# A change to a kernel

A Trainium2 kernel in raw Bass. Each change is traced through the code before it is run; then its result is given, and at the end why.

## The inputs

From the reference program:

~~~python
kernel_name = 'mk_macaron_d1_jaxref_r8_f5e803'
_drawn_inputs = setup_inputs
def setup_inputs(seed: int=0):
    np.random.seed(seed)
    _w = jnp.asarray
    def _L0_attn_setup():
        import jax, jax.numpy as jnp
        import numpy as np
        NUM_HEADS = 16
        EPS = float(jnp.finfo(jnp.float32).eps)
        def rms_norm(x, w):
            ms = jnp.mean(x * x, axis=-1, keepdims=True)
            return x * jax.lax.rsqrt(ms + EPS) * w
        key = jax.random.key(seed)
        k = jax.random.split(key, 5)
        B, N, D = (4, 256, 128)
        Dh = D // NUM_HEADS
        return {'x': jax.random.normal(k[0], (B, N, D), dtype=jnp.float32), 'Wq': jax.random.normal(k[1], (D, D), dtype=jnp.float32) * 0.02, 'Wk': jax.random.normal(k[2], (D, D), dtype=jnp.float32) * 0.02, 'Wv': jax.random.normal(k[3], (D, D), dtype=jnp.float32) * 0.02, 'Wo': jax.random.normal(k[4], (D, D), dtype=jnp.float32) * 0.02, 'qn_w': jnp.ones((Dh,), dtype=jnp.float32), 'kn_w': jnp.ones((Dh,), dtype=jnp.float32)}
    _L0_attn_in = _L0_attn_setup()
    def _L0_ffn_setup():
        import jax, jax.numpy as jnp
        import numpy as np
        K = 2
        key = jax.random.key(seed)
        ks = jax.random.split(key, 7)
        B, S, D, E = (2, 256, 128, 8)
        H = 4 * D
        sd = 1.0 / np.sqrt(D)
        sh = 1.0 / np.sqrt(H)
        return {'x': jax.random.normal(ks[0], (B, S, D), jnp.float32), 'Wr': jax.random.normal(ks[1], (D, E), jnp.float32) * sd, 'br': jax.random.normal(ks[2], (E,), jnp.float32) * sd, 'W1': jax.random.normal(ks[3], (E, D, H), jnp.float32) * sd, 'b1': jax.random.normal(ks[4], (E, H), jnp.float32) * sd, 'W2': jax.random.normal(ks[5], (E, H, D), jnp.float32) * sh, 'b2': jax.random.normal(ks[6], (E, D), jnp.float32) * sh}
    _L0_ffn_in = _L0_ffn_setup()
    _d = {'L0_attn_x': _L0_attn_in['x'], 'L0_attn_Wq': _L0_attn_in['Wq'], 'L0_attn_Wk': _L0_attn_in['Wk'], 'L0_attn_Wv': _L0_attn_in['Wv'], 'L0_attn_Wo': _L0_attn_in['Wo'], 'L0_attn_qn_w': _L0_attn_in['qn_w'], 'L0_attn_kn_w': _L0_attn_in['kn_w'], 'L0_ffn_Wr': _L0_ffn_in['Wr'], 'L0_ffn_br': _L0_ffn_in['br'], 'L0_ffn_W1': _L0_ffn_in['W1'], 'L0_ffn_b1': _L0_ffn_in['b1'], 'L0_ffn_W2': _L0_ffn_in['W2'], 'L0_ffn_b2': _L0_ffn_in['b2']}
    _x0 = _d['L0_attn_x']
    _d['L0_attn_x'] = jax.random.normal(jax.random.fold_in(jax.random.key(seed), 1), (4, 1024, 128), dtype=_x0.dtype)
    del _x0
    return _d
def setup_inputs(seed=0):
    import zlib
    import numpy as np
    out = dict(_drawn_inputs(seed))
    spreads = {'L0_attn_qn_w': (1.0, 0.6), 'L0_attn_kn_w': (1.0, 0.6)}
    factors = {'L0_attn_Wq': 5.068, 'L0_attn_Wk': 4.381, 'L0_attn_Wv': 3.987, 'L0_attn_Wo': 4.207}
    for name, (base, spread) in spreads.items():
        noise = np.random.default_rng([zlib.crc32(name.encode()), seed]).standard_normal(out[name].shape)
        drawn = base * np.exp(spread * noise) if base else spread * noise
        out[name] = jnp.asarray(drawn.astype(out[name].dtype))
    for name, factor in factors.items():
        out[name] = (out[name] * factor).astype(out[name].dtype)
    return out
~~~

## The kernel

This version passes the check below. Parts that the changes do not touch are left out, as marked.

~~~python
from contextlib import ExitStack
import concourse.bass as bass
from concourse import mybir
F32 = mybir.dt.float32
F16 = mybir.dt.float16
I32 = mybir.dt.int32
ALU = mybir.AluOpType
ACT = mybir.ActivationFunctionType
AX = mybir.AxisListType
P = 128
BATCH, N, D = 4, 1024, 128
E, HID = 8, 512
HC = HID // P
TILES = BATCH * N // P
SIZES = ((4, 8, 8, 12), (16, 8, 8))
GROUPS = max(len(sizes) for sizes in SIZES)
PIECES = 3
GT = max(max(sizes) for sizes in SIZES)
ST = 256
SUB = ST // P
FULL = 2 * TILES * P // ST
NST = FULL + E - 1
ENDS = tuple(tuple(max(0, 2 * sum(sizes[:g + 1]) * P // ST - (E - 1)) for g in range(len(sizes) - 1)) + (NST,)
             for sizes in SIZES)
LEVELS = ((8, 16), (16, 24))
CAP = BATCH * N + ST
ROWS = E * CAP + (NST - FULL) * ST
DUMMY = E * CAP // ST - FULL
# ... lines 29 to 40 left out
XD = D + 2
NOROW = 1 << 20
BIG = 3e38
class Group:
    def __init__(self, f, g):
        self.f, self.g, self.ph = f, g, len(SIZES[0]) * f + g
# ... lines 47 to 50 left out
        self.plan = PIECES * f + self.pieces
# ... lines 52 to 55 left out
        self.quads = range((f * TILES + self.start) // 4, (f * TILES + self.start + self.tiles) // 4)
        self.cols = slice(self.start, self.start + self.tiles)
        self.scattered = 16 * 2 * sum(SIZES[i][g] for i in range(f + 1))
        self.at = self.start if f == 0 and g < 2 else 0
STAGE = [[Group(f, g) for g in range(len(SIZES[f]))] for f in range(2)]
FIRST, SECOND = STAGE
PHASES = FIRST + SECOND
def whole(f, t):
# ... lines 64 to 66 left out
    if t < far:
        return 2 * far * P // ST + E - 1 + max(0, STAGE[f][-1].start - far)
# ... lines 69 to 71 left out
HEADS = 16
DH = D // HEADS
SCALE = DH ** -0.5
EPS_RMS = 1.1920928955078125e-07
BT = N // P
QUADS = HEADS // 4
SLOTS = 4
KROWS = SLOTS * DH
# ... lines 80 to 82 left out
VW = 16
# ... lines 84 to 90 left out
class Plan:
    def __init__(self, blocks, bank, after=None, apart=()):
        self.blocks = blocks
        keys = list(after.event) if after else []
        self.bank = dict(after.bank) if after else {}
        keys += [(kind, n) for block in blocks for kind, n, step in block if step is not None]
        self.event = {key: i for i, key in enumerate(keys)}
        for i, key in enumerate(keys):
            self.bank.setdefault(key, bank(i, *key))
        self.apart = {key: i + 1 for i, key in enumerate(key for key in keys if key in apart)}
        self.emptied = {key: i + 1 for i, key in enumerate(key for key in keys if key not in apart)}
        self.former = {}
        last = {}
        for key in keys:
            self.former[key] = last.get(self.bank[key])
            last[self.bank[key]] = key
def turned(t):
    return [("turn_qk", t, 0)]
def project(b):
    items = []
# ... lines 111 to 121 stand in the diff
def combines(tiles):
    return [("combine", t, None) for t in tiles]
def norm(q, kind="norm"):
    return [(kind, (q, part), None) for part in range(4)]
def rsqrt_of(first, last):
    return [("rsqrt", (first, last, part), None) for part in range(4)]
def first_batch():
    blocks = [combines(range(4)), norm(0)]
    blocks.append(combines((4, 5)) + [("turn_x", 0, 0), ("qkv", 0, 1)])
    blocks.append(combines((6, 7)) + [("qkv", 1, 0), ("turn_x", 2, 1), ("sums", 0, None), ("sums", 1, None)])
    blocks.append(norm(1) + [("qkv", 2, 0), ("qkv", 3, 1)])
    blocks.append([("turn_x", 4, 0), ("sums", 2, None), ("sums", 3, None), ("qkv", 4, 1)])
    blocks.append([("qkv", 5, 0), ("turn_x", 6, 1), ("sums", 4, None), ("sums", 5, None)])
    blocks.append([("qkv", 6, 0), ("qkv", 7, 1), ("sums", 6, None), ("sums", 7, None)])
    blocks.append(rsqrt_of(0, BT) + [("split", 0, None)])
    blocks.append([("split", 1, None), ("turn_qk", 0, 0), ("turn_qk", 1, 1)])
    blocks.append([("split", 2, None), ("turn_qk", 2, 1), ("split", 3, None)])
    blocks.append([("turn_qk", 3, 0), ("split", 4, None), ("turn_qk", 4, 1)])
    return [[] for _ in range(NST - len(blocks))] + blocks
def pick(ph):
    return [("pick", (ph, k), None) for k in range(2)]
def routing(ph):
    quads = PHASES[ph].quads
    items = [("r_turn", quads[0], 0)]
    for q in quads:
        items += [("r_turn", q + 1, 0)] * (q + 1 in quads) + [("router", q, 0)]
    return items + pick(ph) + [("count", ph, 0), ("place", ph, None)]
def fast_plan():
    plan = [[]]
    r, A, B = SECOND[0].quads[0], SECOND[0].ph, SECOND[1].ph
# ... lines 152 to 155 left out
    for K in range(NB + 4):
# ... lines 157 to 203 left out
        if K == 21:
            items.append(("router", r, 7))
        if K == 22:
            items.append(("r_turn", r + 1, 7))
        if K == 23:
            items = items[:1] + [("router", r + 1, 1)] + items[1:]
        if K == 24:
            items = items[:1] + [("r_turn", r + 2, 1)] + items[1:2] + [("router", r + 2, 3)] + items[2:]
        if K == 25:
            items = items[:1] + [("r_turn", r + 3, 1)] + items[1:2] + [("router", r + 3, 3)] + items[2:3] + pick(A)[:1] + items[3:] + pick(A)[1:]
            items += [("count", A, 7), ("place", A, None)]
        if K == 27:
            items.append(("plan", A, None))
        if K == 28:
            items.append(("r_turn", r + 4, 7))
        if K == 29:
            items = items[:2] + [("assign", A, None), ("router", r + 4, 3)] + items[2:] + [("r_turn", r + 5, 6)]
        if K == 30:
            items = items[:1] + [("router", r + 5, 1)] + items[1:2] + pick(B)[:1] + items[2:] + pick(B)[1:]
            items += [("count", B, 7), ("place", B, None)]
        if K >= NB:
            n = K - 4
            turn_o = [(kind, m, 0) for kind, m, _ in turn_o]
            items = evac + turn_o + [("turn_a", n, 0)] * (K == NB) + [("turn_a", n + 1, 0)] * (n + 1 < NB) + [("wo", n, 0)]
        steps = [step for _, _, step in items if step is not None]
        assert steps == sorted(steps), (K, items)
        plan.append(items)
    return plan
def general_plan():
    plan = []
    for b in range(BATCH):
# ... lines 235 to 241 left out
        for G in SECOND[:2]:
            if b == (G.start + G.tiles) // BT:
                items += [x for n in G.quads for x in norm(n - TILES // 4, "rnorm")] + routing(G.ph)
                if G is SECOND[0]:
                    items += [("plan", G.ph, None), ("assign", G.ph, None)]
        plan.append(items)
    plan[-1] += norm(SECOND[2].quads[0] - TILES // 4, "rnorm")
    return plan
def routes():
    def turn(quads):
        return [("r_turn", n, 0) for n in quads]
    def router(quads):
        return [("router", n, 0) for n in quads]
    def places(G):
        return [("count", G.ph, 0), ("place", G.ph, None)]
# ... lines 257 to 269 stand in the diff
               places(SECOND[2]), plan(SECOND[2])[:1], [], plan(SECOND[2])[1:], [],
               [("gates", SECOND[0].ph, None), ("gates", SECOND[1].ph, None)], [], [], [], [("gates", SECOND[2].ph, None)]]]
    for f in range(2):
        beside[f] += [[] for _ in range(NST - len(beside[f]))]
    for t in range(CLOSED):
        beside[1][29 + t // 3 if t < 16 else 35 + (t - 16) // 2].append(("close", t, None))
    return blocks + beside[0] + beside[1], beside, ahead
PREFIX = Plan(first_batch(), lambda i, kind, n: 7)
FAST = Plan(fast_plan(), lambda i, kind, n: 6 + i % 2 if kind in ("turn_a", "wo") and n >= NB - 4 else 7, PREFIX)
GENERAL = Plan(general_plan(), lambda i, kind, n: 6 + i % 2, PREFIX)
_blocks, BESIDE, _ahead = routes()
STARTING = sum(step is not None for block in _blocks[:_ahead] for _, _, step in block)
TURNS = [("r_turn", n) for n in range(TILES // 4)]
ROUTES = Plan(_blocks, lambda i, kind, n: 7 if i >= STARTING else i % 4, apart=TURNS)
class Link:
    def __init__(self, eng, sem, at=0):
        self.eng, self.sem, self.at = eng, sem, at
# ... lines 287 to 290 left out
def build(nc, x_in, wq, wk, wv, wo, qn, kn, wr, br, w1, b1, w2, b2, out):
    xs_dram = nc.dram_tensor("sorted_x", [ROWS, XD], F32).ap()
    y_dram = nc.dram_tensor("chosen_y", [2 * TILES * P, D], F32).ap()
    with ExitStack() as ctx:
        def sb(name, shape, dt=F32):
            return ctx.enter_context(nc.sbuf_tensor(name, shape, dt))
        def sem(name):
            return ctx.enter_context(nc.semaphore(name))
        psum = ctx.enter_context(nc.psum_tensor("psum", [P, 8, 512], F32))
        bank = [psum[:, i, :] for i in range(8)]
        ident = sb("ident", [P, P])
        ones = sb("ones", [P, P])
        before = sb("before", [P, P])
# ... lines 304 to 312 left out
        zeros = sb("zeros", [P, SUB, XD])
# ... lines 314 to 321 left out
        w_rows = sb("w_rows", [P, 4, D])
        w8 = sb("w8", [P, 3, DH])
        ident_h = sb("ident_h", [P, P], F16)
        wview = [w[:, :].rearrange("p (e s) -> p e s", e=E) for w in weights]
        X = sb("X", [P, TILES, D])
# ... lines 327 to 356 left out
        gate = [sb(f"gate{k}", [P, TILES]) for k in range(2)]
# ... lines 358 to 381 left out
        xst = carve([P, 2, ST])
        wbuf = carve([P, 2, WSTEP])
        hid = carve([P, 2, HC, ST])
        yt = carve([P, 2, ST])
# ... lines 386 to 397 left out
        V = sb("V", [P, 2, BT, HEADS, VW])
# ... lines 399 to 401 left out
        ss = sb("ss", [P, BT, 2 * HEADS])
        rs = sb("rs", [P, BT, 2 * HEADS])
        rst = sb("rst", [P, BT, 2 * HEADS])
        qh = sb("qh", [P, 2, 2 * D])
        stack = sb("stack", [P, 2, 2, HEADS, SLOTS, DH], F16)
# ... lines 407 to 421 left out
        g_v = arena[:, 2624:2624 + BT * 4 * VW].rearrange("p (c r v) -> p c r v", c=BT, r=4)
# ... lines 423 to 447 left out
        w_turned = sem("w_turned")
        w_copied = sem("w_copied")
        a_loaded = sem("a_loaded")
        w_again = sem("w_again")
        x_loaded = [sem(f"x_loaded{g}") for g in range(TILES // 4)]
        r_loaded = sem("r_loaded")
        w_loaded = sem("w_loaded")
        b_loaded = sem("b_loaded")
        spare_in = sem("spare_in")
# ... lines 457 to 462 stand in the diff
        bias_in = sem("bias_in")
        xn_ready = sem("xn_ready")
        scaled = sem("scaled")
        xn_act = sem("xn_act")
        turns_read = sem("turns_read")
        diff_ready = sem("diff_ready")
        gate_exp = sem("gate_exp")
        r_full = sem("r_full")
        r_read = sem("r_read")
        picks = sem("picks")
        routed = sem("routed")
        scattered = [sem(f"scattered{g}") for g in range(GROUPS)]
# ... lines 475 to 490 left out
        def full(pl):
            return r_full if pl is ROUTES else aux_full
        def freed(pl, key):
            if key in pl.apart:
                return turns_read, pl.apart[key]
            return (r_read if pl is ROUTES else aux_read), pl.emptied[key]
        def turned_rows(n):
            if any(n in G.quads for G in SECOND[:2]):
                return own[:, 4 * (n % 2):4 * (n % 2) + 4, :].rearrange("p s d -> p (s d)")
            return xt[:, n % 2, :]
        block = ctx.enter_context(nc.Block())
# ... lines 502 to 508 left out
        @block.sync
        def _(sp):
# ... lines 511 to 522 left out
            sp.dma_start(br_sb[:, :], br.rearrange("(a e) -> a e", a=1).to_broadcast([P, E])).then_inc(r_loaded, 16)
            sp.wait_ge(consts, 1)
# ... lines 525 to 528 left out
            for i, w in enumerate((wq, wk, wv, wo)):
                sp.dma_start(w_rows[:, i, :], w).then_inc(a_loaded, 16)
            for i, w in enumerate((qn, kn)):
                sp.dma_start(w8[:, i, :], w.rearrange("(a d) -> a d", a=1).to_broadcast([P, DH]))\
                    .then_inc(a_loaded, 16)
            load_weights(0, w_loaded)
            def part(dram, at):
                return dram[bass.ds(at, ST), :].rearrange("(j p) d -> p j d", p=P)
            blank = zeros[:, :, :]
            for i in range(NST - FULL):
                sp.dma_start(part(xs_dram, E * CAP + i * ST), blank).then_inc(spare_in, 16)
            def experts(f):
                def load(n):
                    N = f * NST + n
                    for G in STAGE[f]:
                        if n == G.first:
                            if G.pieces:
                                sp.wait_ge(planned, G.plan)
                            sp.wait_ge(scattered[G.g], G.scattered)
# ... lines 548 to 552 left out
                    at = sp.value_load(r_at[0:1, n:n + 1], min_val=0, max_val=ROWS - ST)
# ... lines 554 to 564 left out
                def blank_ends():
                    sp.wait_ge(planned, STAGE[f][-1].plan)
                    for e in range(E):
                        at = sp.value_load(fill_at[0:1, e:e + 1], min_val=0, max_val=E * CAP - ST)
# ... lines 569 to 597 left out
        @block.gpsimd
        def _(pool):
            link = Link(pool, pool_link)
            link(pool.memset(zeros[:, :, :], 0.0))
            pool.memset(zeros[:, :, D], float(NOROW)).then_inc(consts, 1)
            link(pool.memset(ident[:, :], 0.0))
            pool.affine_select(out=ident[:, :], in_=ident[:, :], compare_op=ALU.not_equal, fill=1.0, base=0,
                               pattern=[[-1, P]], channel_multiplier=1).then_inc(consts, 1)
            link(pool.memset(before[:, :], 0.0))
            pool.affine_select(out=before[:, :], in_=before[:, :], compare_op=ALU.is_ge, fill=1.0, base=0,
                               pattern=[[-1, P]], channel_multiplier=1).then_inc(consts, 1)
            pool.iota(erow_i[:, :], pattern=[[-1, E]], base=E, channel_multiplier=0)
            pool.iota(ecap_i[:, :], pattern=[[CAP, E]], base=0, channel_multiplier=0)
            pool.iota(etile_i[:, :], pattern=[[0, PIECES], [CAP // ST, E]], base=0, channel_multiplier=0)
# ... lines 612 to 620 left out
            pool.memset(ones[:, :], 1.0).then_inc(consts, 1)
            def scatter(G):
                pool.wait_ge(routed, G.ph + 1)
                for i in range(G.start, G.start + G.tiles):
                    for k in range(2):
                        pool.indirect_dma_start(xs_dram, bass.IndirectOffsetOnAxis(ap=dest[:, k, i:i + 1], axis=0),
                                                XN[:, i, :], None).then_inc(scattered[G.g], 16)
            def send(f, n):
                N = f * NST + n
# ... lines 630 to 639 left out
            def normalise(t, alink):
                heads = qh[:, t % 2, :].rearrange("p (h d) -> p h d", d=DH)
                keys = heads[:, HEADS:, :]
# ... lines 643 to 645 left out
                alink(pool.tensor_tensor(heads, qk[:, t % BT, :].rearrange("p (h d) -> p h d", d=DH),
                                         rs[:, t % BT, :].unsqueeze(2).to_broadcast([P, 2 * HEADS, DH]), ALU.mult))
                pool.tensor_tensor(keys, keys, w8[:, 2, :].unsqueeze(1).to_broadcast([P, HEADS, DH]), ALU.mult)\
                    .then_inc(normalised, 1)
            def beside(items, pl, alink):
                for kind, n, _ in items:
                    if kind == "sums":
                        square(pl, n)
                    elif kind == "split":
                        normalise(n, alink)
                    elif kind == "place":
                        scatter(PHASES[n])
# ... lines 658 to 665 stand in the diff
            for n, items in enumerate(PREFIX.blocks):
                if items:
                    for sent in range(sent, sent_by(n)):
                        send(0, sent)
                    sent = sent_by(n)
                    beside(items, PREFIX, link)
            for n in range(sent, NST):
                send(0, n)
            branch(pool, lambda pl: attend(pl, Link(pool, pool_alink)))
            for n in range(SOON):
                send(1, n)
            scatter(SECOND[2])
            for n in range(SOON, NST):
                send(1, n)
        @block.vector
        def _(dve):
# ... lines 682 to 693 left out
            def layer_norm(tiles, ready, link=link, parts=range(4)):
                n = len(tiles)
                if 0 in parts:
                    for i, t in enumerate(tiles):
                        last = dve.bn_stats(stats[:, i, :], X[:, t, :])
                    link(last)
                    for i in range(n):
                        last = dve.bn_aggr(mv[:, i, :], stats[:, i, :])
                    link(last)
# ... lines 703 to 710 left out
            def wide(ap):
                return ap.unsqueeze(2).to_broadcast([P, ap.shape[1], E])
            def norm_routed(f, tiles, link, parts=range(4)):
                if f and 0 in parts:
                    for G in FIRST:
                        dve.wait_ge(scattered[G.g], 32 * G.tiles)
                layer_norm(tiles, xn_ready, link, parts)
            def pick(ph, k, link):
                G = PHASES[ph]
                n = G.tiles
                s = s2[:, 0:n, :] if k else sc[:, G.at:G.at + n, :]
                e = eq[:, 0, 0:n, :]
                link(dve.tensor_reduce(mx[k][:, 0:n], s, AX.X, ALU.max))
                link(dve.tensor_tensor(e, s, wide(mx[k][:, 0:n]), ALU.is_equal))
                link(dve.tensor_tensor(e, e, erow[:, :].unsqueeze(1).to_broadcast([P, n, E]), ALU.mult))
                first = fst[:, 0:n] if k else XN[:, G.cols, D + 1]
                link(dve.tensor_reduce(first, e, AX.X, ALU.max))
                link(dve.tensor_tensor(oh[:, k, 0:n, :], e, wide(first), ALU.is_equal))
                if k == 0:
                    link(dve.scalar_tensor_tensor(out=s2[:, 0:n, :], in0=oh[:, 0, 0:n, :], scalar=-BIG,
                                                  in1=s, op0=ALU.mult, op1=ALU.add))
                if k == 0:
                    return
                dve.tensor_tensor(both[:, 0:n, :], oh[:, 0, 0:n, :], oh[:, 1, 0:n, :], ALU.add).then_inc(picks, 1)
                dve.tensor_tensor(diff[:, G.g, 0:n], mx[1][:, 0:n], mx[0][:, 0:n], ALU.subtract)\
                    .then_inc(diff_ready, 1)
            def gates(G):
                n = G.tiles
                dve.wait_ge(gate_exp, G.ph + 1)
                link(dve.tensor_scalar(den[:, 0:n], e2[:, G.g, 0:n], 1.0, None, ALU.add))
                link(dve.reciprocal(den[:, 0:n], den[:, 0:n]))
                link(dve.tensor_scalar(gate[0][:, G.cols], den[:, 0:n], 0.5, None, ALU.mult))
                link(dve.tensor_tensor(gate[1][:, G.cols], gate[0][:, G.cols], e2[:, G.g, 0:n], ALU.mult))
# ... lines 744 to 750 left out
            def place_rows(ph, link):
                G = PHASES[ph]
# ... lines 753 to 756 left out
                link(dve.tensor_tensor(eq[:, :, 0:n, :], oh[:, :, 0:n, :],
                                       place[:, 0:n, :].unsqueeze(1).to_broadcast([P, 2, n, E]), ALU.mult))
                link(dve.tensor_reduce(dst_f[:, :, 0:n], eq[:, :, 0:n, :], AX.X, ALU.add))
                dve.tensor_copy(dest[:, :, G.cols], dst_f[:, :, 0:n]).then_inc(routed, 1)
# ... lines 761 to 765 left out
            def plan_tiles(ph, link):
                G = PHASES[ph]
# ... lines 768 to 770 left out
                else:
                    dve.tensor_scalar(bound_i[:, 0:J - 1, :], known[:, 0:J - 1, :], float(ST - 1), None, ALU.add)
                link(dve.tensor_scalar(bound_i[:, J - 1, :], known[:, 2 + G.g, :], float(ST - 1 if G.final else 0),
                                       None, ALU.add))
                link(dve.tensor_scalar(bound_i[:, 0:J, :], bound_i[:, 0:J, :], ST.bit_length() - 1, None,
                                       ALU.logical_shift_right))
                link(dve.tensor_copy(bound[:, 1:J + 1, :], bound_i[:, 0:J, :]))
                if J > 1:
                    for limit, op in ((J, ALU.min), (0, ALU.max)):
                        link(dve.tensor_tensor(bound[:, 1:J, :], bound[:, 1:J, :],
                                               bound[:, limit, :].unsqueeze(1).to_broadcast([P, J - 1, E]), op))
# ... lines 782 to 800 left out
            def assign(ph, link):
                G = PHASES[ph]
# ... lines 803 to 805 left out
                link(dve.tensor_tensor(over[:, 0:n, 0:W],
                                       ends[:, src, PAD:PAD + W].unsqueeze(1).to_broadcast([P, n, W]),
                                       pos[:, 0:n].unsqueeze(2).to_broadcast([P, n, W]), ALU.is_le))
                link(dve.tensor_tensor(prod[:, 0:n, 0:W], over[:, 0:n, 0:W],
                                       step_t[:, 0:W].unsqueeze(1).to_broadcast([P, n, W]), ALU.mult))
                link(dve.tensor_reduce(acc[:, 0:n], prod[:, 0:n, 0:W], AX.X, ALU.add))
                link(dve.tensor_tensor(acc[:, 0:n], acc[:, 0:n], pos[:, 0:n], ALU.add))
                link(dve.tensor_scalar(acc[:, 0:n], acc[:, 0:n], coef[:, 0:1], float(ST), ALU.add, ALU.mult))
                link(dve.tensor_copy(r_at[:, at], acc[:, 0:n]))
                link(dve.tensor_tensor(prod[:, 0:n, 0:W], over[:, 0:n, 0:W],
                                       estep[:, 0:W].unsqueeze(1).to_broadcast([P, n, W]), ALU.mult))
# ... lines 817 to 819 left out
            def combine(f, t):
# ... lines 821 to 823 left out
                for k in range(2):
                    ins = dve.scalar_tensor_tensor(out=X[:, t, :], in0=chosen[f][:, at, k, :],
                                                   scalar=gate[k][:, t:t + 1], in1=X[:, t, :],
# ... lines 827 to 832 left out
            def experts(f):
                def turned(n):
                    N = f * NST + n
# ... lines 836 to 839 left out
                    dve.tensor_copy(xst[:, N % 2, :], bank[4][:, 0:ST]).then_inc(xst_full, 1)
                def rows(n):
                    N = f * NST + n
# ... lines 843 to 845 left out
                    dve.tensor_copy(ys[N % YSLOTS], bank[5][:, 0:ST].rearrange("p (j d) -> p j d", d=D))\
                        .then_inc(ys_full, 1)
                turned(0)
                for n in range(NST):
# ... lines 850 to 853 left out
                    aside(ROUTES, BESIDE[f][n], link)
                    if f == 0:
                        aside(PREFIX, PREFIX.blocks[n], link)
# ... lines 857 to 860 left out
            def evac_o(pl, K):
# ... lines 862 to 864 left out
                dve.tensor_copy(oT[:, K % 2, :], bank[6]).then_inc(ot_full, 1)
# ... lines 866 to 869 left out
            def sums(t):
                dve.wait_ge(squared, t + 1)
                dve.tensor_reduce(ss[:, t % BT, :], sq[:, t % 2, :].rearrange("p (h d) -> p h d", d=DH),
                                  AX.X, ALU.add).then_inc(summed, 1)
            def rsqrt_qk(first, last, part, alink):
                rows = slice(first % BT, first % BT + last - first)
                if part == 0:
                    dve.wait_ge(summed, last)
                    small = 4.0 ** -Q_POW
                    alink(dve.tensor_scalar(ss[:, rows, :], ss[:, rows, :], small / DH, small * EPS_RMS,
                                            ALU.mult, ALU.add))
                rsqrt(*(a[:, rows, :].rearrange("p t h -> p (t h)") for a in (rs, ss, rst)), alink, (part,))
                if part == 3:
                    dve.sem_inc(rs_ready, last - first)
            def split(pl, t, alink):
# ... lines 885 to 888 left out
                whole = qh[:, u, :].rearrange("p (a h d) -> p a h d", a=2, d=DH)
                def twice(ap):
                    return ap.unsqueeze(2).to_broadcast([P, HEADS, 2, DH])
# ... lines 892 to 897 left out
            def empty(pl, kind, n, link):
                if (kind, n) in pl.apart:
                    return
                src = bank[pl.bank[kind, n]]
# ... lines 902 to 904 left out
                elif kind == "qkv":
                    dve.tensor_copy(qk[:, n % BT, :], src[:, 0:2 * D])
                    ins = dve.tensor_copy(V[:, n // BT % 2, n % BT, :, 0:DH],
                                          src[:, 2 * D:3 * D].rearrange("p (h d) -> p h d", d=DH))
# ... lines 909 to 913 left out
                elif kind == "turn_o":
                    half, g = divmod(n, 4)
                    v = src.rearrange("p (t j r) -> p t j r", t=4, j=4)
                    alink(dve.reciprocal(osum[:, :, :], v[:, :, :, DH]))
                    ins = dve.tensor_tensor(
                        att[:, half % 2, :, g * 4 * DH:(g + 1) * 4 * DH].rearrange("p t (j d) -> p t j d", d=DH),
                        v[:, :, :, 0:DH], osum[:, :, :].unsqueeze(3).to_broadcast([P, 4, 4, DH]), ALU.mult)
# ... lines 921 to 924 left out
                elif kind == "r_turn":
                    if ("router", n - 2) in pl.event:
                        dve.wait_ge(full(pl), pl.event["router", n - 2] + 1)
                    ins = dve.tensor_copy(turned_rows(n), src)
                elif kind == "router":
                    G = next(G for G in PHASES if n in G.quads)
                    at = G.at + 4 * (n - G.quads[0])
                    ins = dve.tensor_tensor(sc[:, at:at + 4, :],
                                            src[:, 0:4 * E].rearrange("p (t e) -> p t e", e=E),
                                            br_sb[:, :].unsqueeze(1).to_broadcast([P, 4, E]), ALU.add)
                    if n == G.quads[-1]:
# ... lines 936 to 950 left out
            def general(pl, b):
                links, base = 13, alink.at
                dve.wait_ge(aux_read, pl.event["turn_qk", (b + 1) * BT - 1] + 1)
                with dve.Fori(0, QUADS) as quad:
                    with dve.Fori(0, BT) as i:
                        turn = quad * BT + i
                        at = (turn + b * QUADS * BT) * 4
                        alink.at = turn * links + base
                        dve.tensor_copy(g_k, kT[b % 2][:, bass.ds(quad, 1), :].rearrange("p a n -> p (a n)"))
                        for r in range(4):
                            dve.tensor_copy(g_v[:, :, r, :],
                                            V[:, b % 2, :, bass.ds(quad * 4 + r, 1), :].rearrange("p c a v -> p c (a v)"))
# ... lines 963 to 965 left out
                        for r in range(4):
# ... lines 967 to 973 left out
                            alink(dve.reciprocal(osum[:, 0, 0:1], bank[4][:, DH:DH + 1]))
                            alink(dve.tensor_scalar(
                                att8[:, bass.ds(i, 1), bass.ds(quad * (4 * DH) + r * DH, DH)]
                                .rearrange("p a n -> p (a n)"),
                                bank[4][:, 0:DH], osum[:, 0, 0:1], None, ALU.mult))
                alink.at = base + QUADS * BT * links
                dve.sem_inc(g_done, 1)
            def aside(pl, items, link):
                for kind, n, step in items:
                    if step is not None:
                        empty(pl, kind, n, link)
                    elif kind == "evac_o":
                        evac_o(pl, n)
                    elif kind == "norm":
                        norm(*n, link)
                    elif kind == "sums":
                        sums(n)
                    elif kind == "rsqrt":
                        rsqrt_qk(*n, link)
                    elif kind == "split":
                        split(pl, n, link)
                    elif kind == "general":
                        general(pl, n)
                    elif kind == "combine":
                        combine(0, n)
                    elif kind == "rnorm":
                        q, part = n
                        if part == 0 and ("wo", 4 * q + 3) in pl.event:
                            dve.wait_ge(aux_read, pl.event["wo", 4 * q + 3] + 1)
                        norm_routed(1, range(4 * q, 4 * (q + 1)), link, (part,))
                    elif kind == "pick":
                        pick(*n, link)
                    elif kind == "place":
                        place_rows(n, link)
                    elif kind == "plan":
                        plan_tiles(n, link)
                    elif kind == "assign":
                        assign(n, link)
                    elif kind == "gates":
                        gates(PHASES[n])
                    elif kind == "close":
                        combine(1, n)
            def attend(pl):
                alink.at = 0
                dve.wait_ge(w_full, NST)
                for items in pl.blocks:
                    aside(pl, items, alink)
                dve.wait_ge(aux_read, len(pl.event))
                dve.sem_inc(attended, 1)
            dve.memset(bank[6], 0.0)
            for buf in (run, ends):
                dve.memset(buf[:, :, 0:PAD], 0.0)
            def constants():
                dve.tensor_copy(ident_h[:, :], ident[:, :])
# ... lines 1028 to 1031 left out
                dve.tensor_scalar(unbounded[:, :], reach[:, :], MAX_BOUND / DH, None, ALU.is_gt).then_inc(bounded, 1)
# ... lines 1033 to 1040 left out
                dve.tensor_copy(w_qkv[:, :], bank[6][:, 0:3 * D])
                dve.tensor_copy(w_o[:, :], bank[6][:, 3 * D:4 * D]).then_inc(w_copied, 1)
            def look(first, last):
                for t in range(first, last):
# ... lines 1045 to 1048 left out
            def scales(first, last):
                at = slice(first, last)
                for t in range(first, last):
                    ins = dve.bn_aggr(mv[:, t, :], stats[:, t, :])
                link(ins)
                link(dve.tensor_scalar(rin[:, at], mv[:, at, 1], EPS_LN, None, ALU.add))
                rsqrt(rout[:, at], rin[:, at], rtmp[:, at])
                dve.scalar_tensor_tensor(out=shift[:, at], in0=mv[:, at, 0], scalar=-1.0, in1=rout[:, at],
                                         op0=ALU.mult, op1=ALU.mult).then_inc(scaled, 1)
            def apply(tiles):
                for t in tiles:
# ... lines 1060 to 1090 stand in the diff
            place_biases(1)
            experts(1)
            for t in range(CLOSED, TILES):
                combine(1, t)
        @block.scalar
        def _(act):
            def gate(G):
                act.wait_ge(diff_ready, G.ph + 1)
                act.activation(e2[:, G.g, 0:G.tiles], diff[:, G.g, 0:G.tiles], ACT.Exp).then_inc(gate_exp, 1)
            def experts(f):
                def fetch(n):
                    N = f * NST + n
                    for G in STAGE[f]:
                        if n == G.first and G.pieces:
                            act.wait_ge(planned, G.plan)
# ... lines 1106 to 1108 left out
                    act.activation(wbuf[:, N % 2, 0:WUSED], weights[f][:, bass.ds(at, WUSED)], ACT.Copy)\
                        .then_inc(w_full, 1)
                fetch(0)
                for n in range(NST):
                    N = f * NST + n
                    for c in range(HC):
                        act.wait_ge(h_full, N * HC + c + 1)
                        act.activation(hid[:, N % 2, c, :], bank[c][:, 0:ST], ACT.Relu,
                                       bias=wbuf[:, N % 2, B1_AT + c:B1_AT + c + 1]).then_inc(relu_done, 1)
# ... lines 1118 to 1120 left out
                    act.activation(yt[:, N % 2, :], bank[6][:, 0:ST], ACT.Identity,
                                   bias=wbuf[:, N % 2, B2_AT:B2_AT + 1]).then_inc(yt_full, 1)
                    if (f, n) in GATES:
                        gate(PHASES[GATES[f, n]])
            def attend(pl):
                if pl is GENERAL:
                    with act.Fori(0, NB * 2 * BT) as n:
                        act.wait_ge(g_maxed, n + 1)
                        act.activation(g_p, psum[:, 0:2, :].rearrange("p b n -> p (b n)"), ACT.Exp,
                                       bias=g_max, scale=g_scale[:, 0:1]).then_inc(g_exp, 1)
# ... lines 1131 to 1139 left out
                    act.activation(probs[:, u % PSLOTS, :], psum[:, at:at + 2, :].rearrange("p b n -> p (b n)"),
                                   ACT.Exp, scale=UNSCALE).then_inc(exp_done, 1)
            def apply(first, last):
                for t in ACT_NORM:
                    if first <= t < last:
                        act.activation(XN[:, t, 0:D], X[:, t, :], ACT.Identity, bias=shift[:, t:t + 1],
                                       scale=rout[:, t:t + 1]).then_inc(xn_act, 1)
            def empty_turn(n):
                act.wait_ge(r_full, ROUTES.event["r_turn", n] + 1)
# ... lines 1149 to 1154 stand in the diff
            act.wait_ge(scaled, 2)
            apply(4, 12)
            empty_turn(1)
            empty_turn(2)
            act.wait_ge(scaled, 3)
            apply(12, 20)
            empty_turn(3)
            empty_turn(4)
            apply(20, 28)
            empty_turn(5)
            empty_turn(6)
            apply(28, 32)
# ... lines 1167 to 1174 stand in the diff
            for G in SECOND[:2]:
                gate(G)
            experts(1)
        @block.tensor
        def _(pe):
            def experts(f):
                def turn(n):
                    N = f * NST + n
                    pe.wait_ge(xs_in[N % XSLOTS], 16 * (N // XSLOTS + 1))
                    if N:
                        pe.wait_ge(xst_full, N)
                    for j in range(SUB):
                        mm = pe.transpose(bank[4][:, j * P:(j + 1) * P], xs[:, N % XSLOTS, j, 0:D], ident[:, :])
                    mm.then_inc(xs_turned, 1)
                def back(n):
                    N = f * NST + n
# ... lines 1191 to 1193 left out
                    for j in range(SUB):
                        mm = pe.transpose(bank[5][:, j * P:(j + 1) * P], yt[:, N % 2, j * P:(j + 1) * P],
                                          ident[:, :])
                    mm.then_inc(o_full, 1)
                turn(0)
                for n in range(NST):
                    N = f * NST + n
                    if n + 1 < NST:
                        turn(n + 1)
                    pe.wait_ge(xst_full, N + 1)
                    pe.wait_ge(w_full, N + 1)
                    for c in range(HC):
                        pe.matmul(bank[c][:, 0:ST], wbuf[:, N % 2, c * P:(c + 1) * P], xst[:, N % 2, :],
# ... lines 1207 to 1213 left out
                    fills(ROUTES, BESIDE[f][n])
                    if f == 0:
                        fills(PREFIX, PREFIX.blocks[n], 0)
                    for c in range(HC):
                        pe.wait_ge(relu_done, N * HC + c + 1)
                        mm = pe.matmul(bank[6][:, 0:ST], wbuf[:, N % 2, W2_AT + c * D:W2_AT + (c + 1) * D],
                                       hid[:, N % 2, c, :], start=(c == 0), stop=(c == HC - 1))
                    mm.then_inc(y_full, 1)
                    if f == 0:
                        fills(PREFIX, PREFIX.blocks[n], 1)
                back(NST - 1)
            def fill(pl, kind, n):
                former = pl.former[kind, n]
                dst = bank[pl.bank[kind, n]]
                if former is not None:
                    pe.wait_ge(*freed(pl, former))
                if kind == "turn_x":
                    for j in range(2):
                        pe.wait_ge(xnorm, n + j + 1)
                        mm = pe.transpose(dst[:, j * P:(j + 1) * P], XN[:, n + j, 0:D], ident[:, :])
# ... lines 1234 to 1243 left out
                elif kind == "turn_o":
                    pe.wait_ge(ot_full, n + 1)
                    for j in range(4):
                        mm = pe.transpose(dst[:, j * P:(j + 1) * P], oT[:, n % 2, j * P:(j + 1) * P], ident[:, :])
                elif kind == "turn_a":
# ... lines 1249 to 1252 left out
                    mm = pe.transpose(dst[:, 0:P], att8[:, n % 8, :], ident[:, :])
# ... lines 1254 to 1256 left out
                elif kind == "r_turn":
                    for j in range(4):
                        t = 4 * n + j
                        if t >= TILES:
                            pe.wait_ge(xn_ready, t - TILES + len(DVE_NORM) + 1)
                        elif t in DVE_NORM:
                            pe.wait_ge(xn_ready, DVE_NORM.index(t) + 1)
                        else:
                            pe.wait_ge(xn_act, ACT_NORM.index(t) + 1)
                        mm = pe.transpose(dst[:, j * P:(j + 1) * P], XN[:, (4 * n + j) % TILES, 0:D], ident[:, :])
                elif kind == "router":
# ... lines 1268 to 1272 left out
                elif kind == "count":
                    pe.wait_ge(picks, n + 1)
# ... lines 1275 to 1279 left out
            def scores(K, c):
# ... lines 1281 to 1287 left out
                for j in range(4):
                    rows = slice(j * KROWS, (j + 1) * KROWS)
                    to = 2 * ((2 * s + j // 2) % RING) + j % 2
                    mm = pe.matmul(bank[to], kT[b % 2][rows, g, c * P:(c + 1) * P],
# ... lines 1292 to 1294 left out
            def values(K, c):
# ... lines 1296 to 1300 left out
                for j in range(4):
                    u = 2 * c + j // 2
                    mm = pe.matmul(bank[6][32 * j:32 * j + VW, :], V[:, b % 2, c, 4 * g + j, :],
# ... lines 1304 to 1306 left out
            def fills(pl, block, at=None):
                for kind, n, step in block:
                    if step is not None and (at is None or step == at):
                        fill(pl, kind, n)
            def general(b):
                with pe.Fori(0, QUADS * BT) as i:
                    turn = i + b * QUADS * BT
                    pe.wait_ge(g_ready, turn + 1)
                    for r in range(4):
                        n = turn * 4 + (r + 1)
                        rows = slice(r * KROWS, (r + 1) * KROWS)
                        for h in range(2):
                            mm = pe.matmul(bank[h], g_q[rows, :], g_k[rows, h * 512:(h + 1) * 512],
# ... lines 1320 to 1322 left out
                        for c in range(BT):
                            mm = pe.transpose(bank[2 + c // 4][:, c % 4 * P:(c % 4 + 1) * P],
                                              g_p[:, c * P:(c + 1) * P], ident[:, :])
                        mm.then_inc(g_turned, 1)
                        pe.wait_ge(g_copied, n)
                        for c in range(BT):
                            mm = pe.matmul(bank[4][:, 0:VW], g_pt[:, c * P:(c + 1) * P], g_v[:, c, r, :],
                                           start=(c == 0), stop=(c == BT - 1))
                        mm.then_inc(g_out, 1)
            def attend(pl):
                if pl is GENERAL:
                    for items in pl.blocks:
# ... lines 1335 to 1340 left out
                fills(pl, pl.blocks[0])
                LAG = 2
                for K in range(NB):
# ... lines 1344 to 1346 left out
                    for c in range(BT):
                        if K == 0:
                            pe.wait_ge(aux_read, pl.event["turn_qk", max(c, EARLY - 1)] + 1)
                        scores(K, c)
                        s = BT * K + c - LAG
                        if s >= 0:
                            values(s // BT, s % BT)
                        fills(pl, pl.blocks[K + 1], c)
                    if K == NB - 1:
                        for c in range(BT - LAG, BT):
                            values(K, c)
                for K in range(NB, NB + 4):
# ... lines 1359 to 1365 stand in the diff
                mm = pe.transpose(bank[6][:, i * D:(i + 1) * D], w_rows[:, i, :], ident[:, :])
            mm.then_inc(w_turned, 1)
# ... lines 1368 to 1376 stand in the diff
                pe.matmul(bank[7][:, 0:P], ident[:, :], ident[:, :], start=True, stop=True)
            branch(pe, attend)
            experts(1)
_INS = ['L0_attn_x', 'L0_attn_Wq', 'L0_attn_Wk', 'L0_attn_Wv', 'L0_attn_Wo', 'L0_attn_qn_w', 'L0_attn_kn_w',
        'L0_ffn_Wr', 'L0_ffn_br', 'L0_ffn_W1', 'L0_ffn_b1', 'L0_ffn_W2', 'L0_ffn_b2']
def kernel(**inputs):
    import numpy as _np
    import concourse.bacc as _bacc
    from concourse import mybir as _mybir
    from concourse.bass_utils import run_bass_kernel_spmd as _run
# ... lines 1387 to 1396 left out
~~~

## The check

Each version is built for the chip and then run in the instruction-level simulator with its race detector on. The run must end, and the outputs must be finite and agree with the reference within bounds. A version can fail by a data race, a semaphore race, a deadlock, NaN or inf, wrong values, a read of memory that it has not written, or a refusal by the build. The simulator fills memory that was never written with NaN and refuses most reads of bytes that still belong to an earlier tile.

## Change 1, to the kernel above

~~~diff
--- before.py
+++ after.py
@@ -111,11 +111,11 @@
     for t in range(b * BT, (b + 1) * BT, 2):
         items += [("turn_x", t, 0), ("qkv", t, 0), ("qkv", t + 1, 0), ("sums", t, None), ("sums", t + 1, None)]
     return items + rsqrt_of(b * BT, (b + 1) * BT)
-GATES = {(0, 3): FIRST[3].ph, (1, 12): SECOND[2].ph}
+GATES = {(0, 0): FIRST[0].ph, (0, 1): FIRST[1].ph, (0, 2): FIRST[2].ph, (0, 3): FIRST[3].ph, (1, 12): SECOND[2].ph}
 SOON = 4
 CLOSED = 24
 EARLY = 5
-DVE_NORM = (0, 1, 4, 5, 6, 7)
+DVE_NORM = (0, 1, 10, 11)
 ACT_NORM = tuple(t for t in range(TILES) if t not in DVE_NORM)
 def sent_by(n):
     return min(n - 1, (4 * n - 49) * 2 // 5)
@@ -257,13 +257,13 @@
     def plan(G):
         return [("plan", G.ph, None), ("assign", G.ph, None)]
     A, B, C, last = FIRST
-    blocks = [turn(A.quads) + router(A.quads) + turn(B.quads) + pick(A.ph), router(B.quads), places(A) + pick(B.ph), places(B),
-              plan(B), turn(C.quads) + router(C.quads) + pick(C.ph) + places(C) + turn(last.quads[:2]) + router(last.quads[:1])
-              + turn(last.quads[2:]) + router(last.quads[1:]) + plan(C)]
+    blocks = [turn(A.quads) + router(A.quads) + turn(B.quads[:1]) + pick(A.ph), places(A),
+              turn(B.quads[1:]) + router(B.quads), pick(B.ph), places(B), plan(B),
+              turn(C.quads) + router(C.quads) + pick(C.ph) + places(C),
+              turn(last.quads[:2]) + router(last.quads[:1]) + turn(last.quads[2:]) + router(last.quads[1:]) + pick(last.ph)]
     ahead = len(blocks)
     r = SECOND[2].quads[0]
-    picks = pick(last.ph)
-    beside = [[picks[:1], picks[1:] + places(last)[:1], places(last)[1:], [], plan(last)[:1], plan(last)[1:], [],
+    beside = [[places(last), plan(C)[:1], plan(C)[1:], [], plan(last)[:1], plan(last)[1:], [],
                [("gates", 0, None), ("gates", 1, None)], [("gates", 2, None), ("gates", 3, None)]],
               [[("r_turn", r, 0)] + norm(7, "rnorm"), [("plan", SECOND[1].ph, None), ("router", r, 0)],
                [("r_turn", r + 1, 0), ("assign", SECOND[1].ph, None)], [("router", r + 1, 0)], pick(SECOND[2].ph),
@@ -457,6 +457,7 @@
         ends_in = sem("ends_in")
         planned = sem("planned")
         consts = sem("consts")
+        padded = sem("padded")
         pool_link = sem("pool_link")
         dve_link = sem("dve_link")
         bias_t = sem("bias_t")
@@ -658,8 +659,6 @@
             def attend(pl, alink):
                 for items in pl.blocks:
                     beside(items, pl, alink)
-            link(pool.memset(V[:, :, :, :, :], 0.0))
-            pool.memset(V[:, :, :, :, DH:DH + 1], 1.0).then_inc(consts, 1)
             for G in FIRST:
                 scatter(G)
             sent = 0
@@ -1060,31 +1059,32 @@
                     dve.tensor_scalar(XN[:, t, 0:D], X[:, t, :], mv[:, t, 0:1], rout[:, t:t + 1],
                                       ALU.subtract, ALU.mult).then_inc(xn_ready, 1)
             one, two = FIRST[0].tiles, FIRST[0].tiles + FIRST[1].tiles
-            first_pick, second_scores, second_pick, second_place, first_plan, others = ROUTES.blocks[:6]
             look(0, one)
             scales(0, one)
             apply(t for t in DVE_NORM if t < one)
             look(one, two)
             scales(one, two)
-            apply(t for t in DVE_NORM if t >= one)
             dve.wait_ge(consts, 4)
             dve.wait_ge(r_loaded, 16 * 2)
-            aside(ROUTES, first_pick, link)
+            aside(ROUTES, ROUTES.blocks[0], link)
+            apply(t for t in DVE_NORM if t >= one)
+            aside(ROUTES, ROUTES.blocks[1], link)
             look(two, 16)
-            aside(ROUTES, second_scores, link)
-            aside(ROUTES, second_pick, link)
+            aside(ROUTES, ROUTES.blocks[2], link)
+            aside(ROUTES, ROUTES.blocks[3], link)
             look(16, 22)
-            aside(ROUTES, second_place, link)
+            aside(ROUTES, ROUTES.blocks[4], link)
             look(22, TILES)
             scales(two, TILES)
-            aside(ROUTES, first_plan, link)
+            aside(ROUTES, ROUTES.blocks[5], link)
             constants()
-            aside(ROUTES, others, link)
-            dve.wait_ge(xn_act, len(ACT_NORM))
-            dve.wait_ge(consts, 5)
+            aside(ROUTES, ROUTES.blocks[6], link)
             dve.wait_ge(bias_t, 1)
             link(dve.tensor_copy(bias_cols[:, :], bank[7][:, 0:E * (HC + 1)]))
             place_biases(0)
+            aside(ROUTES, ROUTES.blocks[7], link)
+            dve.wait_ge(xn_act, len(ACT_NORM))
+            dve.wait_ge(padded, 2 * 2)
             experts(0)
             branch(dve, attend)
             dve.wait_ge(w_again, 16 * (1 + E))
@@ -1149,6 +1149,13 @@
                 if n >= 2:
                     act.wait_ge(r_full, ROUTES.event["router", n - 2] + 1)
                 act.activation(turned_rows(n), bank[ROUTES.bank["r_turn", n]], ACT.Copy).then_inc(turns_read, 1)
+            act.wait_ge(consts, 1)
+            for b in range(2):
+                pads = V[:, b, :, :, :].rearrange("p c h v -> p (c h) v")
+                act.activation(pads[:, :, DH + 1:], zeros[:, 0, 0:VW - DH - 1].unsqueeze(1).to_broadcast([P, BT * HEADS, VW - DH - 1]),
+                               ACT.Copy).then_inc(padded, 1)
+                act.activation(pads[:, :, DH:DH + 1], zeros[:, 0, 0:1].unsqueeze(1).to_broadcast([P, BT * HEADS, 1]),
+                               ACT.Copy, bias=1.0).then_inc(padded, 1)
             act.wait_ge(scaled, 1)
             apply(0, 4)
             empty_turn(0)
@@ -1167,8 +1174,6 @@
             empty_turn(7)
             act.wait_ge(w_loaded, 16 * LOADS_W)
             act.wait_ge(bias_in, 1)
-            for G in FIRST[:3]:
-                gate(G)
             experts(0)
             branch(act, attend)
             act.wait_ge(bias_in, 2)
@@ -1359,7 +1364,7 @@
                     fills(pl, pl.blocks[K + 1])
             pe.wait_ge(consts, 4)
             pe.wait_ge(r_loaded, 16 * 2)
-            for block in ROUTES.blocks[:4]:
+            for block in ROUTES.blocks[:5]:
                 fills(ROUTES, block)
             pe.wait_ge(a_loaded, 16 * 6)
             for i in range(4):
@@ -1368,9 +1373,12 @@
             pe.wait_ge(b_loaded, 32)
             pe.transpose(bank[7][:, 0:E * HC + E], bias_rows[:, :], ident[0:E * HC + E, 0:E * HC + E])\
                 .then_inc(bias_t, 1)
-            for block in ROUTES.blocks[4:6]:
+            for block in ROUTES.blocks[5:8]:
                 fills(ROUTES, block)
             pe.wait_ge(w_copied, 1)
+            pe.wait_ge(scattered[1], FIRST[1].scattered - 32)
+            for _ in range(5):
+                pe.matmul(bank[6][:, 0:ST], ident[:, :], w_rows[:, 0:2, :].rearrange("p a d -> p (a d)"), start=True, stop=True)
             experts(0)
             pe.wait_ge(aux_read, len(PREFIX.event))
             for _ in range(8):
~~~

### Trace

1. Hunks in order.
   - `GATES` gains steps (0,0) to (0,2), and `DVE_NORM` becomes (0,1,10,11).
   - `routes()` is regrouped into eight blocks; `count` of `last` stays beside step 0, and `plan(C)` moves to steps 1 and 2.
   - Semaphore `padded` is added.
   - Pool loses its two memsets of `V` and the fifth `consts` increment.
   - Vector order changes: `place_biases(0)` goes before the last block, the `xn_act` wait moves later, and `consts` 5 becomes `padded` 4.
   - ScalarE writes columns 8 to 15 of `V`, and loses the three early gates.
   - TensorE fills `blocks[:5]`, then `[5:8]`, then waits on `scattered[1]` and runs five matmuls into bank 6.

2. Gates. `gate(G)` waits `diff_ready` at ph+1. All four first-stage picks now lie in blocks 0, 3, 6 and 7, before Vector's `experts(0)`. ScalarE runs gates 0, 1, 2, 3 after steps 0, 1, 2, 3. Vector's `gates` at beside 7 needs `gate_exp` up to 2 and at beside 8 up to 4. The counts rise in phase order, so nothing waits on a later event.

3. `DVE_NORM`. `xn_ready` reaches 1 and 2 for tiles 0 and 1, and 3 and 4 for tiles 10 and 11. TensorE's `DVE_NORM.index(t) + 1` gives 3 for tile 10. Tiles 4 to 9 go to ScalarE after `scaled` 2, and `apply(4, 12)` precedes `empty_turn(1)` and `empty_turn(2)`. Does block 0 need tile 10? It holds `r_turn` 0 and 1 only, tiles 0 to 7. `r_turn` 2 is in block 2, after Vector's second apply. Second-stage waits use `len(DVE_NORM)`, so they follow the new length.

4. Bank table. Quads are A 0, B 1-2, C 3-4, last 5-7. Keys by index: turn0, router0, turn1, count0, turn2, router1, router2, count1, turn3, turn4, router3, router4, count2, turn5, turn6, router5, turn7, router6, router7. That is 19, so `STARTING` is 19 and count3 goes to bank 7.
   - First reuse: turn2 on bank 0 waits `turns_read` 1.
   - Middle: count2 (12) on bank 0 waits for turn3, `turns_read` 4.
   - Last: router7 (18) on bank 2 waits for turn6, `turns_read` 7.
   Every former owner is emptied by an earlier item of its reader.

5. `xt` slots. `empty_turn(7)` waits for router5, index 15, and turn7 is index 16, so the wait is met first. `empty_turn(2)` waits router0 and `empty_turn(5)` waits router3. The slot n%2 is always read before it is overwritten.

6. `oh` and `both` are shared by phases. Count0 and place A precede pick B, and B's precede pick C. C's are in block 6, while pick `last` ends block 7, and `last` is placed at beside 0. Emptying count requires TensorE to have read `both`, so each overwrite is ordered.

7. Could `plan(C)` see counts of `last`, since count3 now precedes it? It reads `known[:, 2 + G.g, :]`, slot 4 for C, against slot 5 for `last`. It also reads `known[:, 0:J-1, :]`; the lines that store these are left out, and levels 8 and 16 both lie before tile 20. No overwrite is shown. C first feeds step 5 (20·128·2/256 gives 20 for C's end, 12 - 7 = 5 for its start), and assignment is at beside 2. The loads for steps 0 to 4 do not need it.

8. Bank 7 and the biases. TensorE's bias transpose precedes block 6's fills, and Vector waits `bias_t` after block 6. Could count3 overwrite bank 7 early? Count3 waits `picks` 4, raised by block 7, after the linked copy of bank 7. That closes it. ScalarE reaches `bias_in` only after `empty_turn(7)`, which needs fills TensorE makes without `bias_in`. No cycle.

9. `V`. `VW - DH - 1` is 7; columns 9 to 15 get zeros and column 8 gets 0 + 1.0. Vector's `qkv` copies fill 0 to 7. The source `zeros[:, 0, 0:7]` is complete at `consts` 1: its memset is linked before the increment, and NOROW sits in column 128. The two loop trips give `padded` 4, the awaited value. ScalarE may read and write SBUF, and Copy is fp32 here. TensorE uses `V` after Vector's later signals, hence after `padded`. The dropped fifth `consts` increment has no shown waiter left.

10. Bank 6 matmuls. `w_copied` 1 comes with the last copy out of bank 6, `w_rows` was covered by `a_loaded` 96, and the output is 256 fp32 columns in one bank. ScalarE reads bank 6 only after `y_full`, following TensorE's own rewrite. The data accesses are ordered.

11. The wait in front of them: `pe.wait_ge(scattered[1], FIRST[1].scattered - 32)`. `FIRST[1].scattered` is 16·2·8 = 256, so the value is 224. Pool's `scatter` issues 16 indirect DMAs, each `.then_inc(scattered[G.g], 16)`, with no wait between them. Which increments make 224? If order of completion were fixed, the first 14 DMAs. The Trainium skill's DMA page says nothing orders DMAs across the 16 engines and that each engine posts its own +1, so an intermediate count does not name which transfers landed. Any 14 full DMAs, or partial counts of all 16, can meet it.

12. Do other DMA waits have that form? `norm_routed` waits 32·G.tiles, 256 here, the whole count; the loader waits `G.scattered`, also whole. `a_loaded` 96 equals its six loads, and `xs_in` is kept per slot. `x_loaded` is one semaphore per quad and `scattered` one per group. Only the new wait stops inside an in-flight set. No data depends on it, but the ambiguity is in the semaphore itself: two more DMAs may increment it unordered with this wait.

13. Can the two last DMAs be ordered before TensorE's wait by something else? The preceding TensorE waits are `consts`, `r_loaded`, fills, `a_loaded`, `b_loaded` and `w_copied`; none follows completion of B's scatters. Nothing closes it. It is no hang, since `routed` 2 comes from block 4.

14. Weighing: the bank table, `V` padding, gates and biases trace through. The hidden stores of `known` leave a small doubt. The wait for 224 of 256 over 16 concurrent DMAs is present on every schedule, and is the fault expected first: a semaphore race, unless the detector takes one queue's DMAs as completing in order.

Verdict before the run: it fails with a semaphore race (chance of passing: 36 in 100).

### Result

The version failed with a semaphore race.

~~~text
SemaphoreRace: PE (I-12486) waits for semaphore $159 scattered1 >= 224, which can be met by Pool (I-1706) (incremented it to 16), Pool (I-1709) (incremented it to 32), Pool (I-1712) (incremented it to 48), Pool (I-1715) (incremented it to 64), Pool (I-1718) (incremented it to 80), Pool (I-1721) (incremented it to 96), Pool (I-1724) (incremented it to 112), Pool (I-1727) (incremented it to 128), Pool (I-1730) (incremented it to 144), Pool (I-1733) (incremented it to 160), Pool (I-1736) (incremented it to 176), Pool (I-1739) (incremented it to 192), Pool (I-1742) (incremented it to 208), Pool (I-1745) (incremented it to 224) and also by Pool (I-1712) (incremented it to 48), Pool (I-1715) (incremented it to 64), Pool (I-1718) (incremented it to 80), Pool (I-1721) (incremented it to 96), Pool (I-1724) (incremented it to 112), Pool (I-1727) (incremented it to 128), Pool (I-1730) (incremented 
~~~

## Trying a fix

Step 11 found it: PE's wait on scattered1 for 224 is `FIRST[1].scattered - 32`, which Pool I-1706 through I-1745 can meet, but so can a set beginning at I-1712. The message is cut there. The wait needs the whole count, 256; the other printed scatter waits use whole counts.

~~~diff
--- before.py
+++ after.py
@@ -1377,5 +1377,5 @@
                 fills(ROUTES, block)
             pe.wait_ge(w_copied, 1)
-            pe.wait_ge(scattered[1], FIRST[1].scattered - 32)
+            pe.wait_ge(scattered[1], FIRST[1].scattered)
             for _ in range(5):
                 pe.matmul(bank[6][:, 0:ST], ident[:, :], w_rows[:, 0:2, :].rearrange("p a d -> p (a d)"), start=True, stop=True)
~~~

A wait for 256 needs all 16 DMAs of the second group, so only one set of increments meets it. The second stage adds to the same semaphore only after work that follows this wait. No hang is expected, since `routed` 2 comes from block 4, filled earlier. The remaining risk is a fault the race hid, such as the left-out stores of `known` read by the later `plan(C)`; the traced parts make a pass more likely. Chance of passing: 80 in 100.

The patched version passed the check.

The pass confirms that the whole count of 256 removes the race and causes no hang; the patched version was not run on a chip. The patch cures the ambiguity and keeps the five matmuls, but gives up starting them with two transfers outstanding. Where earlier pacing is wanted, `scattered[0]` with `FIRST[0].scattered` is another whole count; no run tested that. The forecast's doubt about `known` rested on left-out lines.

## Why change 1 failed

For a wait for at least a count of DMA increments, an increment left uncounted has to be ordered after the wait or after the increments that it counted. The check applies this rule. Before the change TensorE had no such wait here.

Only the checker objects. The five matmuls read `ident` and `w_rows`, and their result in bank 6 is discarded. An early release would change only when they run (not run on a chip).

The trace in hindsight. Step 11 decided it, and step 13 held in finding nothing that orders the last two DMAs. One false step: step 1 says "`count` of `last` stays beside step 0". The removed line had `picks[1:] + places(last)[:1]` beside step 1 and the place beside step 2; the new `places(last)` puts both beside step 0. Nothing later turns on it: count3, beside step 0, does precede `plan(C)`, beside step 1, as step 7 says. Step 7's 20 for C's end is the figure before `E - 1` is taken off; `ENDS` gives 13. That step also rests on left-out stores of `known`, and step 12's claim that only the new wait stops inside an in-flight set rests partly on left-out waits. The patched version keeps the regrouped routes, the `V` padding and the moved gates, so those doubts are settled for the check. The doubt in step 14 about one queue's DMAs is settled by the message.

To carry over. When a wait is added on a semaphore that several unordered DMAs increment, compare its value with the full total of those in flight. A smaller value can be met by different subsets, unless the increments left out are ordered after the wait or after the counted ones. The check reports this even if the wait only paces instructions whose result is discarded.
